# A change to a kernel

A Trainium2 kernel in raw Bass. Each change is traced through the code before it is run; then its result is given, and at the end why.

## The inputs

The reference program's inputs, by name, type and shape:

~~~text
dense_ctx: float32 [512, 16]
ids: int32 [512, 32]
tbl_0: float32 [125000, 32]
tbl_1: float32 [1250, 32]
tbl_2: float32 [12500, 32]
tbl_3: float32 [12500, 32]
tbl_4: float32 [12500, 32]
tbl_5: float32 [12500, 32]
tbl_6: float32 [1250, 32]
tbl_7: float32 [1250, 32]
tbl_8: float32 [125000, 32]
tbl_9: float32 [1000, 32]
tbl_10: float32 [1250, 32]
tbl_11: float32 [1250, 32]
tbl_12: float32 [1000, 32]
tbl_13: float32 [125000, 32]
tbl_14: float32 [125000, 32]
tbl_15: float32 [125000, 32]
tbl_16: float32 [1250, 32]
tbl_17: float32 [1250, 32]
tbl_18: float32 [125000, 32]
tbl_19: float32 [125000, 32]
tbl_20: float32 [1250, 32]
tbl_21: float32 [12500, 32]
tbl_22: float32 [1000, 32]
tbl_23: float32 [12500, 32]
tbl_24: float32 [12500, 32]
tbl_25: float32 [1250, 32]
tbl_26: float32 [1000, 32]
tbl_27: float32 [1000, 32]
tbl_28: float32 [1000, 32]
tbl_29: float32 [1250, 32]
tbl_30: float32 [1000, 32]
tbl_31: float32 [1000, 32]
W_top1: float32 [272, 512]
b_top1: float32 [512]
W_top2: float32 [512, 256]
b_top2: float32 [256]
W_top3: float32 [256, 1]
L0_rec_filter_0: float32 [1, 1024, 128]
L0_rec_filter_1: float32 [1, 4096, 128]
~~~

## The kernel

This version passes the check below.

~~~python
from contextlib import ExitStack
import concourse.bass as bass
from concourse import mybir
FP32 = mybir.dt.float32
FP32R = mybir.dt.float32r
INT32 = mybir.dt.int32
ALU = mybir.AluOpType
ACT = mybir.ActivationFunctionType
B, F, D = 512, 32, 32
N1 = N2 = 128
DENSE, H1, H2 = 16, 512, 256
P = 128
BLOCKS = B // P
DC = 4
COLS = DC * P
CPB = D // DC
CHUNKS = BLOCKS * CPB
HG = COLS // N2
GROUPS = F // HG
EACH = GROUPS // 2
SLOTS = DC * GROUPS
SHIFTS = F // 2
COPIES = P // F
UNROLL = 2
CPAIRS = DC // 2
TREE = 3
TOTALS = 4
DVE_PAIR = {0: 1, 4: 0, 8: 2, 12: 3, 16: 4}
PAIR_ORDER = list(DVE_PAIR.values())
PE_PRODUCT = {8: 1, 14: 2, 18: 3, 20: 0, 22: 4}
PRODUCT_ORDER = list(PE_PRODUCT.values())
ACT_HIGH16, DVE_LOW16 = 9, 12
ACT_HIGH, DVE_LOW, DVE_SUM = 25, 28, 0
ACT_X0 = 17
ACT_TURN, PE_TURN, ACT_TURNED = 4, 8, 13
DVE_Z1_HALF, DVE_Z1, DVE_Z2, PE_Z2, ACT_Z2 = 8, 12, 16, 22, 25
STEPS = 5
def dlrm_tower(nc, ids, tables, w0_ab, w0_ba, w0_half, w1, w_top1, b_top1, w_top2, b_top2, w_top3, dense_t,
               identity, parity, x0_dram, out):
    ctx = ExitStack()
    with ctx:
        def sb(name, shape, dt=FP32):
            return ctx.enter_context(nc.sbuf_tensor(name, shape, dt))
        def sem(name):
            return ctx.enter_context(nc.semaphore(name))
        ident = sb("ident", [P, P])
        ids_sb = sb("ids_sb", [P, BLOCKS, F], INT32)
        ids_next = sb("ids_next", [P, F], INT32)
        rows_next = sb("rows_next", [P, F, D])
        rows = sb("rows", [P, BLOCKS, F, D])
        x0 = [sb(f"x0_{i}", [P, F, DC]) for i in range(2)]
        turn_in = sb("turn_in", [P, DC * F])
        turned = sb("turned", [P, P])
        x4 = [sb(f"x4_{i}", [P, COLS]) for i in range(2)]
        shifts = [sb(f"shifts_{i}", [P, STEPS, COLS]) for i in range(2)]
        pair = [sb(f"pair_{i}", [P, COLS]) for i in range(3)]
        pair16 = sb("pair16", [P, COLS])
        pair16_hl = sb("pair16_hl", [P, COLS], FP32R)
        w0_sb = sb("w0_sb", [P, STEPS - 1, N1])
        w0_t = sb("w0_t", [P, STEPS - 1, N1])
        w0_half_sb = sb("w0_half_sb", [P, N1])
        w0_half_r = sb("w0_half_r", [P, N1], FP32R)
        w0_half_hl = sb("w0_half_hl", [P, N1], FP32R)
        parity_sb = sb("parity_sb", [P, 2])
        w1_sb = sb("w1_sb", [P, F, N2])
        w1_high = sb("w1_high", [P, F * N2], FP32R)
        w1_low = sb("w1_low", [P, F * N2], FP32R)
        cur_high = [sb(f"cur_high_{i}", [P, COLS], FP32R) for i in range(2)]
        cur_low = [sb(f"cur_low_{i}", [P, COLS], FP32R) for i in range(2)]
        sum1 = sb("sum1", [P, BLOCKS, DC, P])
        acc = sb("acc", [P, 4, 2, N2])
        parts = [[sb(f"parts_{i}{j}", [P, EACH * HG * N2]) for j in range(2)] for i in range(2)]
        half = sb("half", [P, 1024 + 512])
        left = [sb(f"left_{i}", [P, 2, 2, N2]) for i in range(TOTALS)]
        total = sb("total", [P, 2, N2])
        sum2 = sb("sum2", [P, BLOCKS, 2, N2])
        z2_rows = sb("z2_rows", [P, BLOCKS, N2])
        wt1 = sb("wt1", [P, 2, H1])
        wt1_dense = sb("wt1_dense", [DENSE, H1])
        wt2 = sb("wt2", [P, H1 // P, H2])
        wt3 = sb("wt3", [P, H2 // P])
        bt1 = sb("bt1", [P, H1 // P])
        bt2 = sb("bt2", [P, H2 // P])
        dense_sb = sb("dense_sb", [DENSE, B])
        z1 = sb("z1", [P, B])
        z1_half = sb("z1_half", [P, BLOCKS, 2, P])
        z2 = sb("z2", [P, B])
        free = w1_sb[:].rearrange("p h n -> p (h n)")
        a1 = free[:, 0:H1 // P * B].rearrange("p (k b) -> p k b", b=B)
        a2 = free[:, H1 // P * B:(H1 + H2) // P * B].rearrange("p (k b) -> p k b", b=B)
        y_sb = sb("y_sb", [1, B])
        bank = [ctx.enter_context(nc.psum_tensor(f"bank{i}", [P, COLS], FP32)) for i in range(8)]
        dve_bank, act_bank, cur_bank, turn_bank = bank[0:4], bank[4:6], bank[6], bank[7]
        a1_bank, a2_bank, y_bank = [cur_bank, act_bank[0], act_bank[1], dve_bank[0]], dve_bank[1:3], dve_bank[3]
        ids_in = sem("ids_in")
        w1_in = sem("w1_in")
        w0_in = sem("w0_in")
        top_in = sem("top_in")
        zeroed = sem("zeroed")
        w1_high_done = sem("w1_high_done")
        w1_low_done = sem("w1_low_done")
        w0_done = sem("w0_done")
        w0_half_high = sem("w0_half_high")
        gathered = sem("gathered")
        ids_moved = sem("ids_moved")
        rows_ready = sem("rows_ready")
        x0_ready = sem("x0_ready")
        turn_ready = sem("turn_ready")
        transposed = sem("transposed")
        turned_ready = sem("turned_ready")
        written = sem("written")
        loaded = sem("loaded")
        paired = sem("paired")
        high16 = sem("high16")
        low16 = sem("low16")
        multiplied = sem("multiplied")
        cur_high_ready = sem("cur_high_ready")
        cur_low_ready = sem("cur_low_ready")
        summed = sem("summed")
        for_dve = sem("for_dve")
        for_act = sem("for_act")
        mac = sem("mac")
        act_prod = sem("act_prod")
        tree = sem("tree")
        left_free = sem("left_free")
        folded = sem("folded")
        last_tree = sem("last_tree")
        z1_step = sem("z1_step")
        z2_step = sem("z2_step")
        z2_turned = sem("z2_turned")
        z2_ready = sem("z2_ready")
        top_product = sem("top_product")
        top_relu = sem("top_relu")
        y_ready = sem("y_ready")
        y_out = sem("y_out")
        block = ctx.enter_context(nc.Block())
        MACS = HG * EACH
        PAIRS = CHUNKS * CPAIRS
        WRITES, LOADS = 2, 1 + STEPS
        def wait(eng, semaphore, value):
            if not isinstance(value, int) or value > 0:
                eng.wait_ge(semaphore, value)
        def block_of(chunk):
            if isinstance(chunk, int):
                return chunk // CPB
            return (chunk >> (CPB.bit_length() - 1)).with_bounds(min_val=0, max_val=BLOCKS - 1)
        def in_block(chunk):
            if isinstance(chunk, int):
                return chunk % CPB
            return (chunk & (CPB - 1)).with_bounds(min_val=0, max_val=CPB - 1)
        def products_before(chunk, step):
            return (chunk - 1) * STEPS + PRODUCT_ORDER.index(step) + 1
        def body_loop(eng, body):
            body(0, True, False)
            with eng.Fori(1, CHUNKS // UNROLL - 1) as turn:
                body(turn * UNROLL, False, False)
            body(CHUNKS - UNROLL, False, True)
        @block.sync
        def _(sp):
            sp.dma_start(ids_sb[:], ids.rearrange("(k p) f -> p k f", p=P)).then_inc(ids_in, 16)
            sp.dma_start(ident[:], identity).then_inc(w0_in, 16)
            sp.dma_start(w0_sb[:], w0_ab).then_inc(w0_in, 16)
            sp.dma_start(w0_t[:], w0_ba).then_inc(w0_in, 16)
            sp.dma_start(w0_half_sb[:], w0_half).then_inc(w0_in, 16)
            sp.dma_start(parity_sb[:], parity).then_inc(w0_in, 16)
            sp.dma_start(w1_sb[:], w1.rearrange("(h m) n -> m h n", h=F)).then_inc(w1_in, 16)
            sp.dma_start(wt1[:], w_top1[0:2 * P, :].rearrange("(k p) n -> p k n", p=P)).then_inc(top_in, 16)
            sp.dma_start(wt1_dense[:], w_top1[2 * P:, :]).then_inc(top_in, 16)
            sp.dma_start(wt2[:], w_top2.rearrange("(k p) n -> p k n", p=P)).then_inc(top_in, 16)
            sp.dma_start(wt3[:], w_top3).then_inc(top_in, 16)
            sp.dma_start(bt1[:], b_top1).then_inc(top_in, 16)
            sp.dma_start(bt2[:], b_top2).then_inc(top_in, 16)
            sp.dma_start(dense_sb[:], dense_t).then_inc(top_in, 16)
            def shift_through_dram(c, u):
                sp.wait_ge(turned_ready, c + 1)
                wait(sp, loaded, (c - 1) * (LOADS * 16))
                to = x0_dram[u]
                for first_field, fields in ((0, F), (F, SHIFTS)):
                    if first_field > 0:
                        wait(sp, paired, (c - 1) * STEPS)
                    sp.dma_start(to[first_field:first_field + fields, :].rearrange("f (d b) -> (f d) b", d=DC),
                                 turned[0:fields * DC, :]).then_inc(written, 16)
                sp.wait_ge(written, (c + 1) * (WRITES * 16))
                def load(dst, first_field, field_step):
                    src = bass.AP(to.tensor, to.offset + first_field * COLS,
                                  [[COLS, F], [field_step * COLS, COPIES], [1, COLS]])
                    sp.dma_start(dst, src).then_inc(loaded, 16)
                load(x4[u][:], 0, 0)
                load(shifts[u][:, 0, :], SHIFTS, 0)
                for step in range(1, STEPS):
                    load(shifts[u][:, step, :], (step - 1) * COPIES, 1)
            shift_through_dram(0, 0)
            shift_through_dram(1, 1)
            def body(first_chunk, first, last):
                for u in range(UNROLL):
                    if not last:
                        shift_through_dram(first_chunk + u + 2, u)
            body_loop(sp, body)
            sp.wait_ge(y_ready, 1)
            sp.dma_start(out.rearrange("b o -> o b"), y_sb[:]).then_inc(y_out, 16)
            sp.wait_ge(y_out, 16)
        @block.gpsimd
        def _(pool):
            pool.wait_ge(ids_in, 16)
            for f in range(F):
                nc.gpsimd.indirect_dma_start(
                    out=rows[:, 0, f, :], out_offset=None, in_=tables[f],
                    in_offset=bass.IndirectOffsetOnAxis(ids_sb[:, 0, f:f + 1], 0)).then_inc(gathered, 16)
            def sum_parts(pair_no, t):
                tile = pair_no * 2 + t % 2
                src, width, at = parts[t // 2 % 2][t % 2], EACH * HG * N2 // 2, 0
                if t % 2 == 0:
                    pool.wait_ge(act_prod, (pair_no + 1) * (2 * EACH))
                    pool.wait_ge(mac, (pair_no + 1) * (2 * MACS))
                for level in range(TREE):
                    if level > 0:
                        pool.wait_ge(tree, tile * TREE + level)
                    if level == TREE - 1:
                        dst = left[t // 2 % TOTALS][:, t % 2, :, :].rearrange("p l n -> p (l n)")
                        pool.wait_ge(left_free, pair_no + 1)
                    else:
                        dst = half[:, at:at + width]
                    nc.gpsimd.tensor_tensor(dst, src[:, 0:width], src[:, width:2 * width],
                                            ALU.add).then_inc(tree, 1)
                    src, at, width = dst, at + width, width // 2
            tiles = CPB * DC
            rows_at = tiles - 2 * DC - 3
            EARLY = F * (tiles - 1 - rows_at) // tiles
            late = {t: [] for t in range(tiles)}
            for f in range(EARLY, F):
                late[(f - EARLY) * (rows_at - 1) // (F - EARLY)].append(f)
            for f in range(EARLY):
                late[rows_at + 1 + f * (tiles - 1 - rows_at) // EARLY].append(f)
            def gather(f):
                nc.gpsimd.indirect_dma_start(
                    out=rows_next[:, f, :], out_offset=None, in_=tables[f],
                    in_offset=bass.IndirectOffsetOnAxis(ids_next[:, f:f + 1], 0)).then_inc(gathered, 16)
            def fetch_ids(k):
                nc.gpsimd.tensor_copy(ids_next[:], ids_sb[:, bass.ds(k, 1), :].rearrange(
                    "p o f -> p (o f)")).then_inc(ids_moved, 1)
                pool.wait_ge(ids_moved, k)
            def block_body(k, next_block, one_after):
                for t in range(tiles if next_block else tiles - 1):
                    sum_parts(k * (tiles // 2) + t // 2, t)
                    if next_block and t == rows_at:
                        pool.wait_ge(gathered, (k + 2) * (F * 16))
                        nc.gpsimd.tensor_copy(
                            rows[:, bass.ds(k + 1, 1), :, :].rearrange("p o f d -> p (o f d)"),
                            rows_next[:].rearrange("p f d -> p (f d)")).then_inc(rows_ready, 1)
                        if one_after:
                            fetch_ids(k + 2)
                            pool.wait_ge(rows_ready, k + 2)
                    if (next_block and t < rows_at) or (one_after and t > rows_at):
                        for f in late[t]:
                            gather(f)
            pool.wait_ge(gathered, F * 16)
            nc.gpsimd.memset(half[:, 0:1], 0.0).then_inc(rows_ready, 1)
            fetch_ids(1)
            for f in range(EARLY):
                gather(f)
            with pool.Fori(0, BLOCKS - 2) as k:
                block_body(k, True, True)
            block_body(BLOCKS - 2, True, False)
            block_body(BLOCKS - 1, False, False)
        def rows_of(c):
            return rows[:, bass.ds(block_of(c), 1), :, bass.ds(in_block(c) * DC, DC)].rearrange("p o f d -> p (o f) d")
        def act_x0_waits(act, c):
            wait(act, act_prod, (c - 1) * (2 * EACH * CPAIRS))
            wait(act, mac, (c - 1) * (2 * MACS * CPAIRS))
        def act_x0(act, c, u):
            nc.scalar.copy(x0[u][:], rows_of(c)).then_inc(x0_ready, 1)
        def act_turn_waits(act, c):
            act.wait_ge(rows_ready, block_of(c) + 1)
            wait(act, transposed, c)
        def act_turn(act, c):
            nc.scalar.copy(turn_in[:].rearrange("p (f d) -> p f d", d=DC), rows_of(c)).then_inc(turn_ready, 1)
        def act_turned(act, c):
            act.wait_ge(transposed, c + 1)
            wait(act, written, c * (WRITES * 16))
            nc.scalar.copy(turned[:], turn_bank[:, 0:P]).then_inc(turned_ready, 1)
        def act_high16(act, c):
            act.wait_ge(paired, c * STEPS + PAIR_ORDER.index(0) + 1)
            wait(act, multiplied, products_before(c, 0))
            nc.scalar.copy(pair16_hl[:], pair16[:]).then_inc(high16, 1)
        def act_high(act, c, u):
            act.wait_ge(multiplied, (c + 1) * STEPS)
            wait(act, for_dve, (c - 1) * (2 * EACH * CPAIRS))
            nc.scalar.activation(cur_high[u][:], cur_bank[:], ACT.Relu).then_inc(cur_high_ready, 1)
        @block.scalar
        def _(act):
            act.wait_ge(w0_in, 5 * 16)
            nc.scalar.copy(w0_half_r[:], w0_half_sb[:]).then_inc(w0_half_high, 1)
            act.wait_ge(w1_in, 16)
            nc.scalar.copy(w1_high[:], w1_sb[:].rearrange("m h n -> m (h n)")).then_inc(w1_high_done, 1)
            act_turn_waits(act, 0)
            act_turn(act, 0)
            act_turned(act, 0)
            act_turn_waits(act, 1)
            act_turn(act, 1)
            act_turned(act, 1)
            act_x0(act, 0, 0)
            act_high16(act, 0)
            act_high(act, 0, 0)
            def body(first_chunk, first, last):
                for u in range(UNROLL):
                    c = first_chunk + u
                    for q in range(CPAIRS):
                        pair_no = c * CPAIRS + q
                        if q == 0:
                            act.wait_ge(x0_ready, c + 1)
                        wait(act, tree, (pair_no - 2) * (2 * TREE) + TREE + 1)
                        for e in range(EACH):
                            for ab in range(2):
                                slot = q * 2 * GROUPS + 4 * e + ab
                                if slot == ACT_X0 and not (last and u == UNROLL - 1):
                                    act_x0_waits(act, c + 1)
                                if slot == ACT_TURN and not last:
                                    act_turn_waits(act, c + 2)
                                act.wait_ge(for_act, (pair_no * EACH + e) * 2 + ab + 1)
                                for i in range(HG):
                                    h, at = 2 * e * HG + i, (e * HG + i) * N2
                                    ins = nc.scalar.activation(
                                        parts[q][ab][:, at:at + N2], act_bank[ab][:, i * N2:(i + 1) * N2],
                                        ACT.Copy, scale=x0[u][:, h, 2 * q + ab:2 * q + ab + 1])
                                ins.then_inc(act_prod, 1)
                                if slot == ACT_X0 and not (last and u == UNROLL - 1):
                                    act_x0(act, c + 1, 1 - u)
                                if slot == ACT_HIGH16 and not (last and u == UNROLL - 1):
                                    act_high16(act, c + 1)
                                if slot == ACT_HIGH and not (last and u == UNROLL - 1):
                                    act_high(act, c + 1, 1 - u)
                                if slot == ACT_TURN and not last:
                                    act_turn(act, c + 2)
                                if slot == ACT_TURNED and not last:
                                    act_turned(act, c + 2)
                                if slot == ACT_Z2 and last and u == UNROLL - 1:
                                    act.wait_ge(z2_turned, 1)
                                    nc.scalar.copy(z2[:, 0:B - P], turn_bank[:, 0:B - P]).then_inc(z2_ready, 1)
            body_loop(act, body)
            act.wait_ge(z2_turned, 2)
            nc.scalar.copy(z2[:, B - P:], turn_bank[:, B - P:]).then_inc(z2_ready, 1)
            act.wait_ge(top_in, 7 * 16)
            for i in range(H1 // P):
                act.wait_ge(top_product, i + 1)
                nc.scalar.activation(a1[:, i, :], a1_bank[i][:], ACT.Relu,
                                     bias=bt1[:, i:i + 1]).then_inc(top_relu, 1)
            for i in range(H2 // P):
                act.wait_ge(top_product, H1 // P + i + 1)
                nc.scalar.activation(a2[:, i, :], a2_bank[i][:], ACT.Relu,
                                     bias=bt2[:, i:i + 1]).then_inc(top_relu, 1)
            act.wait_ge(top_product, H1 // P + H2 // P + 1)
            nc.scalar.copy(y_sb[:], y_bank[0:1, :]).then_inc(y_ready, 1)
        def dve_pair(dve, c, u, step):
            dve.wait_ge(loaded, (c + 1) * (LOADS * 16))
            if step == 0:
                wait(dve, low16, c)
                wait(dve, high16, c)
                dst = pair16
            else:
                before = products_before(c + 1, 1) if step == 4 else products_before(c, {1: 4}.get(step, step))
                wait(dve, multiplied, before)
                dst = pair[step % 3]
            nc.vector.tensor_tensor(dst[:], shifts[u][:, step, :], x4[u][:], ALU.mult).then_inc(paired, 1)
        def dve_low16(dve, c):
            dve.wait_ge(high16, c + 1)
            nc.vector.tensor_tensor(pair16_hl[P // 2:, :], pair16[P // 2:, :], pair16_hl[P // 2:, :].bitcast(FP32),
                                    ALU.subtract).then_inc(low16, 1)
        def dve_low(dve, c, u):
            dve.wait_ge(cur_high_ready, c + 1)
            wait(dve, for_dve, (c - 1) * (2 * EACH * CPAIRS))
            nc.vector.scalar_tensor_tensor(
                out=cur_low[u][:], in0=cur_bank[:], scalar=0.0, in1=cur_high[u][:].bitcast(FP32),
                op0=ALU.max, op1=ALU.subtract).then_inc(cur_low_ready, 1)
        def dve_sum(dve, c):
            s1 = sum1[:, bass.ds(block_of(c), 1), :, :].rearrange("p o d b -> p (o d b)")
            wait(dve, summed, c)
            nc.vector.scalar_tensor_tensor(
                out=s1, in0=cur_bank[:], scalar=0.0, in1=s1, op0=ALU.max, op1=ALU.add).then_inc(summed, 1)
        def dve_z2(dve, first_block, end_block):
            dve.wait_ge(folded, end_block * (PAIRS // BLOCKS))
            n = slice(first_block, end_block)
            nc.vector.tensor_tensor(z2_rows[:, n, :], sum2[:, n, 0, :], sum2[:, n, 1, :], ALU.add).then_inc(z2_step, 1)
        def dve_fold(dve, pair_no, q4, k, tree_steps=None):
            dve.wait_ge(tree, (pair_no + 1) * (2 * TREE) if tree_steps is None else tree_steps)
            wait(dve, folded, pair_no)
            nc.vector.tensor_tensor(total[:], left[q4][:, :, 0, :], left[q4][:, :, 1, :],
                                    ALU.add).then_inc(left_free, 1)
            dve.wait_ge(left_free, pair_no + TOTALS + 1)
            s2 = sum2[:, bass.ds(k, 1), :, :].rearrange("p o t n -> p (o t n)")
            nc.vector.scalar_tensor_tensor(
                out=s2, in0=total[:].rearrange("p t n -> p (t n)"), scalar=0.0, in1=s2, op0=ALU.max,
                op1=ALU.add).then_inc(folded, 1)
        @block.vector
        def _(dve):
            nc.vector.memset(sum1[:], 0.0).then_inc(zeroed, 1)
            nc.vector.memset(sum2[:], 0.0).then_inc(zeroed, 1)
            nc.vector.memset(total[:], 0.0).then_inc(left_free, TOTALS)
            dve.wait_ge(w0_in, 5 * 16)
            nc.vector.tensor_tensor(w0_sb[:], w0_sb[:], w0_t[:], ALU.add).then_inc(w0_done, 1)
            dve.wait_ge(w0_half_high, 1)
            dve.wait_ge(w0_done, 1)
            nc.vector.tensor_scalar(w0_t[:, 0, :], w0_half_sb[:], parity_sb[:, 0:1], None, ALU.mult).then_inc(w0_done, 1)
            dve.wait_ge(w0_done, 2)
            nc.vector.scalar_tensor_tensor(
                out=w0_half_hl[:], in0=w0_half_r[:].bitcast(FP32), scalar=parity_sb[:, 1:2], in1=w0_t[:, 0, :],
                op0=ALU.mult, op1=ALU.add).then_inc(w0_done, 1)
            dve.wait_ge(w1_high_done, 1)
            nc.vector.tensor_tensor(w1_low[:], w1_sb[:].rearrange("m h n -> m (h n)"), w1_high[:].bitcast(FP32),
                                    ALU.subtract).then_inc(w1_low_done, 1)
            dve.wait_ge(zeroed, 2)
            for step in PAIR_ORDER:
                dve_pair(dve, 0, 0, step)
                if step == PAIR_ORDER[3]:
                    dve_low16(dve, 0)
            dve_low(dve, 0, 0)
            def body(first_chunk, first, last):
                for u in range(UNROLL):
                    c = first_chunk + u
                    for q in range(CPAIRS):
                        pair_no = c * CPAIRS + q
                        for e in range(EACH):
                            slot = q * 2 * GROUPS + 4 * e
                            if slot == DVE_SUM:
                                dve_sum(dve, c)
                            if e == (3, 1)[q] and not (first and u == 0):
                                dve_fold(dve, pair_no - CPAIRS, (u - 1) * CPAIRS % 4 + q, block_of(c - 1))
                            if not (last and u == UNROLL - 1):
                                if slot == DVE_LOW16:
                                    dve_low16(dve, c + 1)
                                if slot in DVE_PAIR:
                                    dve_pair(dve, c + 1, 1 - u, DVE_PAIR[slot])
                                if slot == DVE_LOW:
                                    dve_low(dve, c + 1, 1 - u)
                            elif slot == DVE_Z1_HALF:
                                dve.wait_ge(summed, CHUNKS)
                                nc.vector.tensor_tensor(z1_half[:], sum1[:, :, 0:2, :], sum1[:, :, 2:4, :],
                                                        ALU.add).then_inc(z1_step, 1)
                            elif slot == DVE_Z1:
                                dve.wait_ge(z1_step, 1)
                                nc.vector.tensor_tensor(z1[:].rearrange("p (k b) -> p k b", k=BLOCKS),
                                                        z1_half[:, :, 0, :], z1_half[:, :, 1, :],
                                                        ALU.add).then_inc(z1_step, 1)
                            elif slot == DVE_Z2:
                                dve_z2(dve, 0, BLOCKS - 1)
                            dve.wait_ge(for_dve, (pair_no * EACH + e + 1) * 2)
                            for n in range(e * HG, (e + 1) * HG):
                                for ab in range(2):
                                    i, h = n % HG, (2 * e + 1) * HG + n % HG
                                    before = dst = acc[:, u * CPAIRS + q, ab, :]
                                    if n == 0:
                                        before = parts[q][ab][:, 0:N2]
                                        dve.wait_ge(act_prod, pair_no * (2 * EACH) + ab + 1)
                                    else:
                                        dve.wait_ge(mac, pair_no * (2 * MACS) + 2 * n + ab - 1)
                                    if n == MACS - 1:
                                        dst = parts[q][ab][:, 0:N2]
                                    nc.vector.scalar_tensor_tensor(
                                        out=dst, in0=dve_bank[e % 2 * 2 + ab][:, i * N2:(i + 1) * N2],
                                        scalar=x0[u][:, h, 2 * q + ab:2 * q + ab + 1], in1=before, op0=ALU.mult,
                                        op1=ALU.add).then_inc(mac, 1)
            body_loop(dve, body)
            dve.wait_ge(act_prod, PAIRS * (2 * EACH))
            src, width = parts[CPAIRS - 1][1], EACH * HG * N2 // 2
            for level in range(TREE):
                if level == 0:
                    dve.wait_ge(mac, PAIRS * (2 * MACS))
                else:
                    dve.wait_ge(last_tree, level)
                dst = src[:, 0:width]
                if level == TREE - 1:
                    dst = left[(PAIRS - 1) % TOTALS][:, 1, :, :].rearrange("p l n -> p (l n)")
                nc.vector.tensor_tensor(dst, src[:, 0:width], src[:, width:2 * width], ALU.add).then_inc(last_tree, 1)
                width //= 2
                if level == 0:
                    dve_fold(dve, PAIRS - 2, (PAIRS - 2) % TOTALS, BLOCKS - 1)
            dve.wait_ge(last_tree, TREE)
            dve_fold(dve, PAIRS - 1, (PAIRS - 1) % TOTALS, BLOCKS - 1, tree_steps=PAIRS * (2 * TREE) - TREE)
            dve_z2(dve, BLOCKS - 1, BLOCKS)
        def pe_turn(pe, c):
            pe.wait_ge(turn_ready, c + 1)
            wait(pe, turned_ready, c)
            nc.tensor.transpose(turn_bank[:, 0:P], turn_in[:], ident[:]).then_inc(transposed, 1)
        def pe_product(pe, c, step):
            if step == PRODUCT_ORDER[0]:
                wait(pe, summed, c)
            if step == 0:
                pe.wait_ge(low16, c + 1)
                ins = nc.tensor.matmul(cur_bank[:], w0_half_hl[:], pair16_hl[:], start=False, stop=False)
            else:
                pe.wait_ge(paired, c * STEPS + PAIR_ORDER.index(step) + 1)
                ins = nc.tensor.matmul(cur_bank[:], w0_sb[:, step - 1, :], pair[step % 3][:],
                                       start=step == PRODUCT_ORDER[0], stop=step == PRODUCT_ORDER[-1])
            ins.then_inc(multiplied, 1)
        def pe_z2(pe, first_block, end_block):
            pe.wait_ge(z2_step, 1 if first_block == 0 else 2)
            for k in range(first_block, end_block):
                last = nc.tensor.transpose(turn_bank[:, k * P:(k + 1) * P], z2_rows[:, k, :], ident[:])
            last.then_inc(z2_turned, 1)
        @block.tensor
        def _(pe):
            pe.wait_ge(w0_in, 5 * 16)
            pe_turn(pe, 0)
            pe_turn(pe, 1)
            pe.wait_ge(w0_done, 3)
            for step in PRODUCT_ORDER:
                pe_product(pe, 0, step)
            pe.wait_ge(w1_low_done, 1)
            def body(first_chunk, first, last):
                for u in range(UNROLL):
                    c = first_chunk + u
                    for q in range(CPAIRS):
                        pair_no = c * CPAIRS + q
                        for g in range(GROUPS):
                            e = g // 2
                            for ab in range(2):
                                if g % 2 == 0:
                                    dst, ready = act_bank[ab], for_act
                                    wait(pe, act_prod, (pair_no * EACH + e - 1) * 2 + ab + 1)
                                else:
                                    dst, ready = dve_bank[e % 2 * 2 + ab], for_dve
                                    wait(pe, mac, (pair_no * EACH + e - 1) * (2 * HG))
                                t = 2 * q + ab
                                cols, fields = slice(t * P, (t + 1) * P), slice(g * COLS, (g + 1) * COLS)
                                slot = q * 2 * GROUPS + 2 * g + ab
                                if slot == 0:
                                    pe.wait_ge(cur_high_ready, c + 1)
                                nc.tensor.matmul(dst[:], cur_high[u][:, cols], w1_high[:, fields],
                                                 start=True, stop=False)
                                nc.tensor.matmul(dst[:], cur_high[u][:, cols], w1_low[:, fields],
                                                 start=False, stop=False)
                                if slot == 0:
                                    pe.wait_ge(cur_low_ready, c + 1)
                                nc.tensor.matmul(dst[:], cur_low[u][:, cols], w1_high[:, fields],
                                                 start=False, stop=True).then_inc(ready, 1)
                                if slot in PE_PRODUCT and not (last and u == UNROLL - 1):
                                    pe_product(pe, c + 1, PE_PRODUCT[slot])
                                if slot == PE_TURN and not last:
                                    pe_turn(pe, c + 2)
                                if slot == PE_Z2 and last and u == UNROLL - 1:
                                    pe_z2(pe, 0, BLOCKS - 1)
            body_loop(pe, body)
            pe.wait_ge(top_in, 7 * 16)
            pe.wait_ge(z1_step, 2)
            pe.wait_ge(act_prod, PAIRS * (2 * EACH))
            for i in range(H1 // P):
                n = slice(i * P, (i + 1) * P)
                if i == H1 // P - 1:
                    pe.wait_ge(mac, PAIRS * (2 * MACS) - 2 * HG)
                nc.tensor.matmul(a1_bank[i][:], wt1[:, 0, n], z1[:], start=True, stop=False)
                nc.tensor.matmul(a1_bank[i][:], wt1_dense[:, n], dense_sb[:], start=False, stop=False)
            pe_z2(pe, BLOCKS - 1, BLOCKS)
            pe.wait_ge(z2_ready, 2)
            for i in range(H1 // P):
                n = slice(i * P, (i + 1) * P)
                nc.tensor.matmul(a1_bank[i][:], wt1[:, 1, n], z2[:], start=False, stop=True).then_inc(top_product, 1)
            for i in range(H2 // P):
                for k in range(H1 // P):
                    if i == 0:
                        pe.wait_ge(top_relu, k + 1)
                    ins = nc.tensor.matmul(a2_bank[i][:], wt2[:, k, i * P:(i + 1) * P], a1[:, k, :],
                                           start=k == 0, stop=k == H1 // P - 1)
                ins.then_inc(top_product, 1)
            for k in range(H2 // P):
                pe.wait_ge(top_relu, H1 // P + k + 1)
                ins = nc.tensor.matmul(y_bank[0:1, :], wt3[:, k:k + 1], a2[:, k, :], start=k == 0,
                                       stop=k == H2 // P - 1)
            ins.then_inc(top_product, 1)
def kernel(**inputs):
    import numpy as np
    import concourse.bacc as bacc
    from concourse.bass_utils import run_bass_kernel_spmd
    f0 = np.asarray(inputs["L0_rec_filter_0"]).reshape(F, F, N1)
    h, shift = np.arange(F)[:, None], np.arange(SHIFTS)[None, :]
    partner = (h + shift) % F
    def by_step(w):
        w = w.reshape(F, STEPS - 1, COPIES, N1).transpose(0, 2, 1, 3)
        return np.ascontiguousarray(w.reshape(P, STEPS - 1, N1))
    back = f0[partner, h]
    back[:, 0] = 0
    low_h = np.arange(F) % SHIFTS
    both = np.stack([f0[low_h, low_h + SHIFTS]] * 2 + [f0[low_h + SHIFTS, low_h]] * 2, axis=1)
    odd = np.arange(P) % 2
    arrays = {
        "ids_dram": np.ascontiguousarray(inputs["ids"]),
        "w0_ab_dram": by_step(f0[h, partner]),
        "w0_ba_dram": by_step(back),
        "w0_half_dram": np.ascontiguousarray(both.reshape(P, N1)),
        "parity_dram": np.stack([odd, 1 - 2 * odd], axis=1).astype(np.float32),
        "w1_dram": np.asarray(inputs["L0_rec_filter_1"]).reshape(F * N1, N2),
        "w_top1_dram": np.asarray(inputs["W_top1"]),
        "b_top1_dram": np.ascontiguousarray(np.asarray(inputs["b_top1"]).reshape(H1 // P, P).T),
        "w_top2_dram": np.asarray(inputs["W_top2"]),
        "b_top2_dram": np.ascontiguousarray(np.asarray(inputs["b_top2"]).reshape(H2 // P, P).T),
        "w_top3_dram": np.ascontiguousarray(np.asarray(inputs["W_top3"]).reshape(H2 // P, P).T),
        "dense_dram": np.ascontiguousarray(np.asarray(inputs["dense_ctx"]).T),
        "identity_dram": np.eye(P, dtype=np.float32),
    }
    for f in range(F):
        arrays[f"table_{f}_dram"] = np.asarray(inputs[f"tbl_{f}"])
    nc = bacc.Bacc("TRN2", target_bir_lowering=False, num_devices=1)
    ap = {n: nc.dram_tensor(n, a.shape, mybir.dt.from_np(a.dtype), kind="ExternalInput").ap()
          for n, a in arrays.items()}
    out = nc.dram_tensor("y_dram", (B, 1), FP32, kind="ExternalOutput").ap()
    x0_dram = nc.dram_tensor("x0_scratch", (2, F + SHIFTS, COLS), FP32, kind="Internal").ap()
    dlrm_tower(nc, ap["ids_dram"], [ap[f"table_{f}_dram"] for f in range(F)], ap["w0_ab_dram"], ap["w0_ba_dram"],
               ap["w0_half_dram"], ap["w1_dram"], ap["w_top1_dram"], ap["b_top1_dram"], ap["w_top2_dram"],
               ap["b_top2_dram"], ap["w_top3_dram"], ap["dense_dram"], ap["identity_dram"], ap["parity_dram"],
               x0_dram, out)
    r = run_bass_kernel_spmd(nc, [arrays], core_ids=[0])
    return r.results[0]["y_dram"]
~~~

## The check

Each version is built for the chip and then run in the instruction-level simulator with its race detector on. The run must end, and the outputs must be finite and agree with the reference within bounds. A version can fail by a data race, a semaphore race, a deadlock, NaN or inf, wrong values, a read of memory that it has not written, or a refusal by the build. The simulator fills memory that was never written with NaN and refuses most reads of bytes that still belong to an earlier tile. The race detector takes semaphore waits and drains, with what follows from them, as order. Queue order serves between TensorE's matmuls and transposes, except in the row-tile case below; on another engine it does not order a compute instruction's write after an earlier compute instruction's read, whatever the distance. It also counts as data races, when nothing orders them, two engines on one PSUM bank and 32-partition quadrant, reads included; two matmuls from different row tiles of one tiling mode into one bank and quadrant; and two Pool instructions in which different Q7 cores both read or both write the same 16 partitions, the cores being counted from each operand's start partition. A wait on an engine's compute instruction covers its earlier compute instructions. Most reads of SBUF or PSUM bytes last written under another tensor's name are refused, padding included.

## Change 1, to the kernel above

~~~diff
--- before.py
+++ after.py
@@ -35,8 +35,9 @@
 ACT_TURN, PE_TURN, ACT_TURNED = 4, 8, 13
 DVE_Z1_HALF, DVE_Z1, DVE_Z2, PE_Z2, ACT_Z2 = 8, 12, 16, 22, 25
 STEPS = 5
+WARM_UP = 16
 def dlrm_tower(nc, ids, tables, w0_ab, w0_ba, w0_half, w1, w_top1, b_top1, w_top2, b_top2, w_top3, dense_t,
-               identity, parity, x0_dram, out):
+               identity, parity, select, x0_dram, out):
     ctx = ExitStack()
     with ctx:
         def sb(name, shape, dt=FP32):
@@ -89,11 +90,16 @@
         a1 = free[:, 0:H1 // P * B].rearrange("p (k b) -> p k b", b=B)
         a2 = free[:, H1 // P * B:(H1 + H2) // P * B].rearrange("p (k b) -> p k b", b=B)
         y_sb = sb("y_sb", [1, B])
+        select_in = parts[0][0][0:F, 0:(1 + STEPS) * P]
+        select_sb = [t[0:F, 0:(1 + STEPS) // 2 * P] for t in (cur_high[0], cur_low[0])]
+        fields_high, fields_low = cur_high[1][0:F, :], cur_low[1][0:F, :]
         bank = [ctx.enter_context(nc.psum_tensor(f"bank{i}", [P, COLS], FP32)) for i in range(8)]
         dve_bank, act_bank, cur_bank, turn_bank = bank[0:4], bank[4:6], bank[6], bank[7]
+        fields_bank, select_bank = act_bank[0], [act_bank[1]] + dve_bank + [act_bank[0]]
         a1_bank, a2_bank, y_bank = [cur_bank, act_bank[0], act_bank[1], dve_bank[0]], dve_bank[1:3], dve_bank[3]
         ids_in = sem("ids_in")
         w1_in = sem("w1_in")
+        select_read = sem("select_read")
         w0_in = sem("w0_in")
         top_in = sem("top_in")
         zeroed = sem("zeroed")
@@ -101,6 +107,11 @@
         w1_low_done = sem("w1_low_done")
         w0_done = sem("w0_done")
         w0_half_high = sem("w0_half_high")
+        select_ready = sem("select_ready")
+        fields_turned = sem("fields_turned")
+        fields_split = sem("fields_split")
+        selected = sem("selected")
+        x4_copied = sem("x4_copied")
         gathered = sem("gathered")
         ids_moved = sem("ids_moved")
         rows_ready = sem("rows_ready")
@@ -158,6 +169,7 @@
         @block.sync
         def _(sp):
             sp.dma_start(ids_sb[:], ids.rearrange("(k p) f -> p k f", p=P)).then_inc(ids_in, 16)
+            sp.dma_start(select_in, select).then_inc(select_read, 16)
             sp.dma_start(ident[:], identity).then_inc(w0_in, 16)
             sp.dma_start(w0_sb[:], w0_ab).then_inc(w0_in, 16)
             sp.dma_start(w0_t[:], w0_ba).then_inc(w0_in, 16)
@@ -172,24 +184,23 @@
             sp.dma_start(bt2[:], b_top2).then_inc(top_in, 16)
             sp.dma_start(dense_sb[:], dense_t).then_inc(top_in, 16)
             def shift_through_dram(c, u):
-                sp.wait_ge(turned_ready, c + 1)
-                wait(sp, loaded, (c - 1) * (LOADS * 16))
+                sp.wait_ge(turned_ready, c)
                 to = x0_dram[u]
                 for first_field, fields in ((0, F), (F, SHIFTS)):
                     if first_field > 0:
                         wait(sp, paired, (c - 1) * STEPS)
                     sp.dma_start(to[first_field:first_field + fields, :].rearrange("f (d b) -> (f d) b", d=DC),
                                  turned[0:fields * DC, :]).then_inc(written, 16)
-                sp.wait_ge(written, (c + 1) * (WRITES * 16))
+                sp.wait_ge(written, c * (WRITES * 16))
                 def load(dst, first_field, field_step):
                     src = bass.AP(to.tensor, to.offset + first_field * COLS,
                                   [[COLS, F], [field_step * COLS, COPIES], [1, COLS]])
                     sp.dma_start(dst, src).then_inc(loaded, 16)
                 load(x4[u][:], 0, 0)
+                wait(sp, loaded, (c - 1) * (LOADS * 16))
                 load(shifts[u][:, 0, :], SHIFTS, 0)
                 for step in range(1, STEPS):
                     load(shifts[u][:, step, :], (step - 1) * COPIES, 1)
-            shift_through_dram(0, 0)
             shift_through_dram(1, 1)
             def body(first_chunk, first, last):
                 for u in range(UNROLL):
@@ -271,12 +282,12 @@
             nc.scalar.copy(x0[u][:], rows_of(c)).then_inc(x0_ready, 1)
         def act_turn_waits(act, c):
             act.wait_ge(rows_ready, block_of(c) + 1)
-            wait(act, transposed, c)
+            wait(act, transposed, c - 1)
         def act_turn(act, c):
             nc.scalar.copy(turn_in[:].rearrange("p (f d) -> p f d", d=DC), rows_of(c)).then_inc(turn_ready, 1)
         def act_turned(act, c):
-            act.wait_ge(transposed, c + 1)
-            wait(act, written, c * (WRITES * 16))
+            act.wait_ge(transposed, c)
+            wait(act, written, (c - 1) * (WRITES * 16))
             nc.scalar.copy(turned[:], turn_bank[:, 0:P]).then_inc(turned_ready, 1)
         def act_high16(act, c):
             act.wait_ge(paired, c * STEPS + PAIR_ORDER.index(0) + 1)
@@ -288,16 +299,21 @@
             nc.scalar.activation(cur_high[u][:], cur_bank[:], ACT.Relu).then_inc(cur_high_ready, 1)
         @block.scalar
         def _(act):
+            act.wait_ge(select_read, 16)
+            for i, dst in enumerate(select_sb):
+                width = (1 + STEPS) // 2 * P
+                nc.scalar.copy(dst, select_in[:, i * width:(i + 1) * width]).then_inc(select_ready, 1)
             act.wait_ge(w0_in, 5 * 16)
             nc.scalar.copy(w0_half_r[:], w0_half_sb[:]).then_inc(w0_half_high, 1)
             act.wait_ge(w1_in, 16)
             nc.scalar.copy(w1_high[:], w1_sb[:].rearrange("m h n -> m (h n)")).then_inc(w1_high_done, 1)
-            act_turn_waits(act, 0)
-            act_turn(act, 0)
-            act_turned(act, 0)
             act_turn_waits(act, 1)
             act_turn(act, 1)
+            act.wait_ge(fields_turned, 1)
+            nc.scalar.copy(fields_high, fields_bank[0:F, :]).then_inc(fields_split, 1)
             act_turned(act, 1)
+            act.wait_ge(selected, 1)
+            nc.scalar.copy(x4[0][:], select_bank[0][:]).then_inc(x4_copied, 1)
             act_x0(act, 0, 0)
             act_high16(act, 0)
             act_high(act, 0, 0)
@@ -351,7 +367,14 @@
             act.wait_ge(top_product, H1 // P + H2 // P + 1)
             nc.scalar.copy(y_sb[:], y_bank[0:1, :]).then_inc(y_ready, 1)
         def dve_pair(dve, c, u, step):
-            dve.wait_ge(loaded, (c + 1) * (LOADS * 16))
+            shifted = shifts[u][:, step, :]
+            if isinstance(c, int) and c == 0:
+                i = PAIR_ORDER.index(step) + 1
+                dve.wait_ge(selected, 1 + i)
+                dve.wait_ge(x4_copied, 1)
+                shifted = select_bank[i][:]
+            else:
+                dve.wait_ge(loaded, c * (LOADS * 16))
             if step == 0:
                 wait(dve, low16, c)
                 wait(dve, high16, c)
@@ -360,7 +383,7 @@
                 before = products_before(c + 1, 1) if step == 4 else products_before(c, {1: 4}.get(step, step))
                 wait(dve, multiplied, before)
                 dst = pair[step % 3]
-            nc.vector.tensor_tensor(dst[:], shifts[u][:, step, :], x4[u][:], ALU.mult).then_inc(paired, 1)
+            nc.vector.tensor_tensor(dst[:], shifted, x4[u][:], ALU.mult).then_inc(paired, 1)
         def dve_low16(dve, c):
             dve.wait_ge(high16, c + 1)
             nc.vector.tensor_tensor(pair16_hl[P // 2:, :], pair16[P // 2:, :], pair16_hl[P // 2:, :].bitcast(FP32),
@@ -408,6 +431,9 @@
             nc.vector.tensor_tensor(w1_low[:], w1_sb[:].rearrange("m h n -> m (h n)"), w1_high[:].bitcast(FP32),
                                     ALU.subtract).then_inc(w1_low_done, 1)
             dve.wait_ge(zeroed, 2)
+            dve.wait_ge(fields_split, 1)
+            nc.vector.tensor_tensor(fields_low, fields_bank[0:F, :], fields_high.bitcast(FP32),
+                                    ALU.subtract).then_inc(fields_split, 1)
             for step in PAIR_ORDER:
                 dve_pair(dve, 0, 0, step)
                 if step == PAIR_ORDER[3]:
@@ -477,8 +503,8 @@
             dve_fold(dve, PAIRS - 1, (PAIRS - 1) % TOTALS, BLOCKS - 1, tree_steps=PAIRS * (2 * TREE) - TREE)
             dve_z2(dve, BLOCKS - 1, BLOCKS)
         def pe_turn(pe, c):
-            pe.wait_ge(turn_ready, c + 1)
-            wait(pe, turned_ready, c)
+            pe.wait_ge(turn_ready, c)
+            wait(pe, turned_ready, c - 1)
             nc.tensor.transpose(turn_bank[:, 0:P], turn_in[:], ident[:]).then_inc(transposed, 1)
         def pe_product(pe, c, step):
             if step == PRODUCT_ORDER[0]:
@@ -499,12 +525,25 @@
         @block.tensor
         def _(pe):
             pe.wait_ge(w0_in, 5 * 16)
-            pe_turn(pe, 0)
+            pe.wait_ge(w0_done, 3)
+            pe.wait_ge(w1_low_done, 1)
+            pe.wait_ge(gathered, (F - 6) * 16)
+            for _ in range(WARM_UP):
+                nc.tensor.matmul(cur_bank[:], w1_high[:, 0:P], w1_high[:, 0:COLS], start=True, stop=True)
+            pe.wait_ge(rows_ready, 1)
+            for d in range(DC):
+                ins = nc.tensor.transpose(fields_bank[0:F, d * P:(d + 1) * P], rows[:, 0, :, d], ident[:])
+            ins.then_inc(fields_turned, 1)
             pe_turn(pe, 1)
-            pe.wait_ge(w0_done, 3)
+            pe.wait_ge(select_ready, 2)
+            pe.wait_ge(fields_split, 2)
+            for i, step in enumerate([-1] + PAIR_ORDER):
+                at = (1 + step) % 3 * P
+                pick = select_sb[(1 + step) // 3][:, at:at + P]
+                nc.tensor.matmul(select_bank[i][:], pick, fields_high, start=True, stop=False)
+                nc.tensor.matmul(select_bank[i][:], pick, fields_low, start=False, stop=True).then_inc(selected, 1)
             for step in PRODUCT_ORDER:
                 pe_product(pe, 0, step)
-            pe.wait_ge(w1_low_done, 1)
             def body(first_chunk, first, last):
                 for u in range(UNROLL):
                     c = first_chunk + u
@@ -580,11 +619,15 @@
     low_h = np.arange(F) % SHIFTS
     both = np.stack([f0[low_h, low_h + SHIFTS]] * 2 + [f0[low_h + SHIFTS, low_h]] * 2, axis=1)
     odd = np.arange(P) % 2
+    copy = np.arange(COPIES)[None, :]
+    picked = [h + 0 * copy, h + SHIFTS + 0 * copy] + [h + step * COPIES + copy for step in range(STEPS - 1)]
+    select = np.arange(F)[:, None] == np.concatenate([p.ravel() % F for p in picked])[None, :]
     arrays = {
         "ids_dram": np.ascontiguousarray(inputs["ids"]),
         "w0_ab_dram": by_step(f0[h, partner]),
         "w0_ba_dram": by_step(back),
         "w0_half_dram": np.ascontiguousarray(both.reshape(P, N1)),
+        "select_dram": select.astype(np.float32),
         "parity_dram": np.stack([odd, 1 - 2 * odd], axis=1).astype(np.float32),
         "w1_dram": np.asarray(inputs["L0_rec_filter_1"]).reshape(F * N1, N2),
         "w_top1_dram": np.asarray(inputs["W_top1"]),
@@ -605,6 +648,6 @@
     dlrm_tower(nc, ap["ids_dram"], [ap[f"table_{f}_dram"] for f in range(F)], ap["w0_ab_dram"], ap["w0_ba_dram"],
                ap["w0_half_dram"], ap["w1_dram"], ap["w_top1_dram"], ap["b_top1_dram"], ap["w_top2_dram"],
                ap["b_top2_dram"], ap["w_top3_dram"], ap["dense_dram"], ap["identity_dram"], ap["parity_dram"],
-               x0_dram, out)
+               ap["select_dram"], x0_dram, out)
     r = run_bass_kernel_spmd(nc, [arrays], core_ids=[0])
     return r.results[0]["y_dram"]
~~~

### Trace

1. Hunks in order.
 - `WARM_UP = 16` and a new `select` argument.
 - Views: `select_in` on `parts[0][0]`, `select_sb` on `cur_high[0]` and `cur_low[0]`, `fields_high`/`fields_low` on `cur_high[1]`/`cur_low[1]`; `fields_bank` = bank4; `select_bank` = [bank5, bank0..3, bank4].
 - New semaphores `select_read`, `select_ready`, `fields_turned`, `fields_split`, `selected`, `x4_copied`.
 - SP: a `select` load; `turned_ready`/`written` counts drop by one chunk; the `loaded` wait moves behind the x4 load; chunk 0 no longer goes through DRAM.
 - ACT: turn counts minus one; copies of select, fields and x4.
 - DVE: `dve_pair` for chunk 0 reads PSUM; `fields_low` added.
 - PE: warm-up matmuls behind `gathered, (F - 6) * 16`, four field transposes, twelve select matmuls.
 - Host: the `select` matrix.

2. Shapes. HG=4, GROUPS=8, EACH=4, so `parts` is 2048 wide and 768 columns fit. Each `select_sb` is [32, 384] inside 512 columns. The host builds six blocks of 32*4=128 columns, hence [32, 768]. Columns come in order x4, h+16, then h+4*(step-1)+copy. The device picks block 1+step: step -1 is block 0, step 0 block 1, step 4 block 5 at `select_sb[1][:, 256:384]`. This matches the loads `load(shifts[u][:, 0, :], SHIFTS, 0)` and `(step - 1) * COPIES, 1`. Values agree.

3. Field transposes. `rows[:, 0, :, d]` is [128, 32] and the output is [32, 128] at column d*128 of bank4. The old DRAM route gave field f, column d*128+b, the same layout. PE waits `rows_ready, 1`, which Pool raises after `gathered, F * 16`, so the rows are written. The split into high and low parts against a 0/1 matrix keeps precision. `fields_bank` is read by ACT (`fields_turned`), then by DVE after `fields_split, 1`, and is rewritten by PE only after `fields_split, 2`. No two engines hold bank4 together.

4. Select matmuls have K=32, M=128, N=512 with FP32R operands that ACT and DVE wrote as FP32R. Bank4 is crossed from a 128-row transpose to a 32-row matmul. Does queue order have to serve there? No: `fields_split, 2` follows `fields_turned` by semaphore. Later full matmuls into banks 0-5 wait `cur_high_ready, 1`; that follows `multiplied` 5, which follows all five `paired`, and so every PSUM read of chunk 0. ACT's bank5 read precedes `x4_copied`, which DVE awaits. Closed.

5. Chunk 0 pairs. PAIR_ORDER is [1,0,2,3,4], so i runs 1..5 and the waits are `selected` 2..6. PE issues the selections in this order and waits for none of the pairs between them. Bank i is finished when DVE reads it, while PE writes other banks. `tensor_tensor` has one PSUM input and one SBUF input, which is legal.

6. Aliases.
 - `cur_high[0]` is rewritten by `act_high(0,0)` after `multiplied` 5, behind all selects on PE.
 - `cur_low[0]` follows `cur_high_ready`.
 - `cur_high[1]` waits `multiplied` 10; DVE's read of it led to `fields_split` 2, already awaited by PE.
 - `parts[0][0]` is rewritten by ACT after `for_act`, behind PE's `select_ready, 2`, so ACT's own earlier reads are ordered by semaphore rather than by its queue.
 - `x4[0]` gets its first DMA at c=2 after `paired` 5.

 All names are unchanged, so no foreign bytes are read.

7. Shifted counts. Chunk 1: turn 1, transposed 1, turned 1, written 32, loaded 96. `dve_pair(1)` waits `loaded` 96; chunk 2 waits 192; the last chunk c=31 waits 31*96. `act_turned(c)` waits `transposed` c and `written` (c-1)*32. Each agrees with one fewer round.

8. Moved `loaded` wait. At chunk c, SP writes `to` before that wait. Can it overwrite DRAM still being read by chunk c-2's loads? `turned_ready` c comes from ACT slot 13 of chunk c-2. That needs PE group 6, past group 5's wait on `mac` for DVE e=0, so DVE slot 0 has run, where `loaded, (c-1)*96` was awaited. At c=3 that is 192, covering chunk 1. The same chain means the moved wait is already met before the x4 load of chunk c is issued, so that load's increment cannot help meet it. Closed.

9. Deadlock. ACT reaches `fields_turned` after `act_turn(1)`. PE needs `w0_done` 3 and `w1_low_done`, both fed by ACT copies that come earlier. `fields_split` 2 comes from DVE after ACT's copy. `act_turned(1)` needs `transposed` 1 from `pe_turn(1)`, which sits before PE's `fields_split` wait. No cycle.

10. Warm-up. `w1_high` is written (`w1_low_done` implies it). `cur_bank` has no reader yet, and the first product has `start=True`. The data are finite and harmless.

11. The wait before it: `pe.wait_ge(gathered, (F - 6) * 16)` asks for 416. Pool issues 32 gathers, each `.then_inc(gathered, 16)`, with no wait between them, so up to 512 is outstanding. Which 26 gathers' worth of increments meet 416? The Trainium skill (DMA: Bandwidth & Descriptors) says two DMAs through the same engine are not ordered and that each DMA's increments come from up to 16 engines finishing independently; an intermediate count does not tell which bytes have landed. So increments of gathers 27 to 32 may help meet the wait. That is a wait that different increments can meet.

12. Is 416 already implied by something earlier on PE? The preceding waits are `w0_in`, `w0_done` and `w1_low_done`, none derived from `gathered`. `rows_ready, 1` comes after the warm-up. Other waits on DMA semaphores stand at full totals, among them `gathered` F*16, `w0_in` 80, `top_in` 112, `written` c*32; `loaded` is covered in step 8. No line fixes the increments for 416. The data stay safe, since the warm-up reads no row.

13. Weighing. Data order, values, counts, space and liveness close. The one open point is the partial wait on `gathered`: harmless to values, but a semaphore race in the check's terms. It stays uncertain whether the detector takes gathers on one Pool queue as ordered. The forecast is a semaphore race at this wait; if that is tolerated, the version passes, with the riskiest access (select matmul into bank4) closed by `pe.wait_ge(fields_split, 2)`.

Verdict before the run: it fails with a semaphore race (chance of passing: 42 in 100).

### Result

The version failed with a semaphore race.

~~~text
SemaphoreRace: PE (I-3856) waits for semaphore $115 gathered >= 416, which can be met by Pool (I-160) (incremented it to 16), Pool (I-163) (incremented it to 32), Pool (I-166) (incremented it to 48), Pool (I-169) (incremented it to 64), Pool (I-172) (incremented it to 80), Pool (I-175) (incremented it to 96), Pool (I-178) (incremented it to 112), Pool (I-181) (incremented it to 128), Pool (I-184) (incremented it to 144), Pool (I-187) (incremented it to 160), Pool (I-190) (incremented it to 176), Pool (I-193) (incremented it to 192), Pool (I-196) (incremented it to 208), Pool (I-199) (incremented it to 224), Pool (I-202) (incremented it to 240), Pool (I-205) (incremented it to 256), Pool (I-208) (incremented it to 272), Pool (I-211) (incremented it to 288), Pool (I-214) (incremented it to 304), Pool (I-217) (incremented it to 320), Pool (I-220) (incremented it to 336), Pool (I-223) (incre
~~~

## Why change 1 failed

Another version passed the same check. Against the failing version:

~~~diff
--- before.py
+++ after.py
@@ -35,6 +35,7 @@
 ACT_TURN, PE_TURN, ACT_TURNED = 4, 8, 13
 DVE_Z1_HALF, DVE_Z1, DVE_Z2, PE_Z2, ACT_Z2 = 8, 12, 16, 22, 25
 STEPS = 5
+LAST_TABLES = 6
 WARM_UP = 16
 def dlrm_tower(nc, ids, tables, w0_ab, w0_ba, w0_half, w1, w_top1, b_top1, w_top2, b_top2, w_top3, dense_t,
                identity, parity, select, x0_dram, out):
@@ -112,6 +113,7 @@
         fields_split = sem("fields_split")
         selected = sem("selected")
         x4_copied = sem("x4_copied")
+        first_gathered = [sem("first_gathered"), sem("last_gathered")]
         gathered = sem("gathered")
         ids_moved = sem("ids_moved")
         rows_ready = sem("rows_ready")
@@ -216,7 +218,8 @@
             for f in range(F):
                 nc.gpsimd.indirect_dma_start(
                     out=rows[:, 0, f, :], out_offset=None, in_=tables[f],
-                    in_offset=bass.IndirectOffsetOnAxis(ids_sb[:, 0, f:f + 1], 0)).then_inc(gathered, 16)
+                    in_offset=bass.IndirectOffsetOnAxis(ids_sb[:, 0, f:f + 1], 0)).then_inc(
+                        first_gathered[f >= F - LAST_TABLES], 16)
             def sum_parts(pair_no, t):
                 tile = pair_no * 2 + t % 2
                 src, width, at = parts[t // 2 % 2][t % 2], EACH * HG * N2 // 2, 0
@@ -254,7 +257,7 @@
                 for t in range(tiles if next_block else tiles - 1):
                     sum_parts(k * (tiles // 2) + t // 2, t)
                     if next_block and t == rows_at:
-                        pool.wait_ge(gathered, (k + 2) * (F * 16))
+                        pool.wait_ge(gathered, (k + 1) * (F * 16))
                         nc.gpsimd.tensor_copy(
                             rows[:, bass.ds(k + 1, 1), :, :].rearrange("p o f d -> p (o f d)"),
                             rows_next[:].rearrange("p f d -> p (f d)")).then_inc(rows_ready, 1)
@@ -264,7 +267,8 @@
                     if (next_block and t < rows_at) or (one_after and t > rows_at):
                         for f in late[t]:
                             gather(f)
-            pool.wait_ge(gathered, F * 16)
+            pool.wait_ge(first_gathered[0], (F - LAST_TABLES) * 16)
+            pool.wait_ge(first_gathered[1], LAST_TABLES * 16)
             nc.gpsimd.memset(half[:, 0:1], 0.0).then_inc(rows_ready, 1)
             fetch_ids(1)
             for f in range(EARLY):
@@ -527,7 +531,7 @@
             pe.wait_ge(w0_in, 5 * 16)
             pe.wait_ge(w0_done, 3)
             pe.wait_ge(w1_low_done, 1)
-            pe.wait_ge(gathered, (F - 6) * 16)
+            pe.wait_ge(first_gathered[0], (F - LAST_TABLES) * 16)
             for _ in range(WARM_UP):
                 nc.tensor.matmul(cur_bank[:], w1_high[:, 0:P], w1_high[:, 0:COLS], start=True, stop=True)
             pe.wait_ge(rows_ready, 1)
~~~

The new PE wait `pe.wait_ge(gathered, (F - 6) * 16)` asks for 416 = 26 × 16. Pool issues 32 gathers of block 0 with no wait between them, each `.then_inc(gathered, 16)`, so 512 can be in flight. Nothing makes the first 26 gathers supply the 416, and gathers 27 to 32 can supply part of it. The message names this wait and lists Pool gathers that can meet it; its list is cut off, so that it runs through all 32 is likely.

The deciding rule is the message's own: different increments can meet the wait. The Trainium skill's DMA page supports it: DMAs finish independently, and an intermediate count does not tell which bytes have landed.

The repair gives the first 26 gathers `first_gathered[0]` and the last six `first_gathered[1]`. The PE wait now equals that semaphore's full total. Pool waits for both before `rows_ready`, and the later wait on `gathered` drops to `(k + 1) * (F * 16)` because block 0 no longer counts there. This cures the ambiguity.

By the code, a chip's values would not suffer. The warm-up reads only `w1_high`, and the transposes of `rows` stay behind `rows_ready, 1`, raised after `gathered, F * 16`. Only the warm-up's start could shift.

On a chip. Only the checker objects to this; by the code and the pages no harm to the result on a chip follows (not run).

The trace in hindsight. Step 11 decided it: 416 against 512 outstanding, with no wait between the gathers. Step 12 rightly found that no earlier PE wait fixes which increments count. The result settles step 13's doubt whether the detector takes gathers on one Pool queue as ordered: it does not take their increments as ordered. The passing version keeps the rest of change 1, so in the simulator the select path and shifted counts pass. No step rested on left-out lines.

To carry over. When a change adds a wait for part of the DMAs that increment one semaphore, check whether later DMAs on it can be in flight with increments ordered neither after the wait nor after the increments it counts; if so, the count does not say which have finished, even when the wait serves only timing.
